# A change to a kernel

A Trainium2 kernel in raw Bass. Each change is traced through the code before it is run; then its result is given, and at the end why.

## The inputs

From the reference program:

~~~python
kernel_name = 'mk_dlrm_tower_d1_rec_r8_c9d72b'
~~~

The reference program's inputs, by name, type and shape:

~~~text
dense_ctx: float32 [1024, 16]
ids: int32 [1024, 39]
tbl_0: float32 [1000, 16]
tbl_1: float32 [1000, 16]
tbl_2: float32 [1250, 16]
tbl_3: float32 [125000, 16]
tbl_4: float32 [12500, 16]
tbl_5: float32 [1000, 16]
tbl_6: float32 [12500, 16]
tbl_7: float32 [1250, 16]
tbl_8: float32 [1000, 16]
tbl_9: float32 [1250, 16]
tbl_10: float32 [1250, 16]
tbl_11: float32 [1000, 16]
tbl_12: float32 [1000, 16]
tbl_13: float32 [125000, 16]
tbl_14: float32 [1000, 16]
tbl_15: float32 [1250, 16]
tbl_16: float32 [125000, 16]
tbl_17: float32 [1000, 16]
tbl_18: float32 [1250, 16]
tbl_19: float32 [125000, 16]
tbl_20: float32 [1000, 16]
tbl_21: float32 [12500, 16]
tbl_22: float32 [1000, 16]
tbl_23: float32 [1250, 16]
tbl_24: float32 [1250, 16]
tbl_25: float32 [12500, 16]
tbl_26: float32 [1250, 16]
tbl_27: float32 [125000, 16]
tbl_28: float32 [125000, 16]
tbl_29: float32 [125000, 16]
tbl_30: float32 [12500, 16]
tbl_31: float32 [1250, 16]
tbl_32: float32 [125000, 16]
tbl_33: float32 [125000, 16]
tbl_34: float32 [1000, 16]
tbl_35: float32 [1000, 16]
tbl_36: float32 [125000, 16]
tbl_37: float32 [1250, 16]
tbl_38: float32 [12500, 16]
W_top1: float32 [272, 512]
b_top1: float32 [512]
W_top2: float32 [512, 256]
b_top2: float32 [256]
W_top3: float32 [256, 1]
L0_rec_w0: float32 [1521, 128]
L0_rec_b0: float32 [128]
L0_rec_w1: float32 [4992, 128]
L0_rec_b1: float32 [128]
L0_rec_w2: float32 [4992, 128]
L0_rec_b2: float32 [128]
~~~

## The kernel

This version passes the check below.

~~~python
from contextlib import ExitStack
import numpy as np
import concourse.bass as bass
from concourse import mybir
ALU = mybir.AluOpType
ACT = mybir.ActivationFunctionType
F32 = mybir.dt.float32
F32R = mybir.dt.float32r
I32 = mybir.dt.int32
P = 128
F = 39
D = 16
S = 128
BATCH = 1024
POINTS = BATCH * D
BLOCK_SAMPLES = P // D
QBLOCKS = 4
QPOINTS = QBLOCKS * P
QUADS = POINTS // QPOINTS
QSAMPLES = QBLOCKS * BLOCK_SAMPLES
SEGQ = 8
SEGMENTS = QUADS // SEGQ
SEGB = SEGQ * QSAMPLES
DISTS = F // 2 + 1
DT = 3
TILES = -(-DISTS // DT)
ROWS = DT * F
LAST_ROWS = (DISTS - (TILES - 1) * DT) * F
GROUPS = 10
GW = 4 * S
FX = F + 1
RING = 5
PARTS = P // F
LROWS = PARTS * F
LOOKUPS = -(-QSAMPLES // PARTS)
H1, H2 = 512, 256
ACT_GROUPS = (0, 2, 4, 5, 7, 9)
DVE_GROUPS = {1: 0, 3: 2, 6: 5, 8: 7}
SLOT = {0: 0, 4: 1, 2: 2, 5: 3, 7: 4, 9: 5}
NA, ND, SLOTS = len(ACT_GROUPS), len(DVE_GROUPS), len(SLOT)
STORED = 16 * 2 * PARTS
CHAIN = 4
LOOKS = (range(0), range(0, 2), range(2, 8), range(8, LOOKUPS))
POOL_SPLIT = ()
DVE_SPLIT = (4, 5, 6)
SPLIT = POOL_SPLIT + DVE_SPLIT
NSPLIT = len(SPLIT)
LATER = ((5,), (6,), (), (), (), (), (), ())
FIRST_LOOKS = 5
EARLY = 5
XD_AHEAD = QBLOCKS
def bass_dlrm_cin_tower(nc, t):
    with ExitStack() as ctx:
        def sb(name, shape, dt=F32):
            return ctx.enter_context(nc.sbuf_tensor(name, shape, dt))
        def psum(name, shape):
            return ctx.enter_context(nc.psum_tensor(name, shape, F32))
        def sem(name):
            return ctx.enter_context(nc.semaphore(name))
        ident = sb("ident", [P, P])
        mask = sb("mask", [P, BLOCK_SAMPLES])
        idx = sb("idx", [LROWS, QUADS * LOOKUPS], I32)
        idx_raw = sb("idx_raw", [LROWS, QUADS * LOOKUPS], I32)
        idx_now = sb("idx_now", [LROWS, LOOKUPS], I32)
        base = sb("base", [LROWS, 1])
        looked = sb("looked", [LROWS, LOOKUPS, D])
        fields = sb("fields", [ROWS, QPOINTS])
        pairs = sb("pairs", [P, TILES, QPOINTS])
        pairs_h = sb("pairs_h", [P, NSPLIT, QPOINTS], F32R)
        pairs_l = sb("pairs_l", [P, NSPLIT, QPOINTS], F32R)
        w0 = sb("w0", [ROWS, TILES, S])
        w0t = sb("w0t", [ROWS, TILES, S])
        w0h = sb("w0h", [ROWS, NSPLIT, S], F32R)
        w0l = sb("w0l", [ROWS, NSPLIT, S], F32R)
        w1h = sb("w1h", [P, F * S], F32R)
        w1l = sb("w1l", [P, F * S], F32R)
        w2 = sb("w2", [P, F, S])
        b0 = sb("b0", [P, 1])
        b2 = sb("b2", [P, 1])
        b2x = sb("b2x", [P, 1])
        x = sb("x", [P, QBLOCKS, FX])
        vh = sb("vh", [P, QPOINTS], F32R)
        vl = sb("vl", [P, QPOINTS], F32R)
        m = sb("m", [P, 2, SLOTS, GW])
        r = sb("r", [P, 2, SLOTS // 2, GW])
        y = sb("y", [P, 2, S])
        xd = sb("xd", [P, XD_AHEAD, FX, BLOCK_SAMPLES])
        g = sb("g", [P, FX, SEGB])
        z1 = sb("z1", [P, BATCH])
        z2 = sb("z2", [P, BATCH])
        bt1 = sb("bt1", [P, H1 // P])
        bt2 = sb("bt2", [P, H2 // P])
        wt3 = sb("wt3", [P, H2 // P])
        w1raw = g[:].rearrange("p i b -> p (i b)")[:, 0:F * S]
        idx_f = r[0:LROWS, 0, 0, 0:QUADS * LOOKUPS]
        wt1 = pairs[:, 0:2, :]
        wt2 = pairs[:, 2:4, :].rearrange("p a (c n) -> p (a c) n", n=H2)
        wt1d = pairs[0:D, 4, :]
        dense = pairs[0:D, 5:7, :]
        hidden = m[:].rearrange("p a c n -> p (a c) n")
        h1 = hidden[:, 0:8, :].rearrange("p (a f) n -> p a f n", a=2)
        h2 = hidden[:, 8:12, :].rearrange("p (a f) n -> p a f n", a=2)
        out_row = r[0:1, 0, 0:2, :]
        pt = psum("pt", [P, RING, GW])
        pv = psum("pv", [P, QPOINTS])
        pg = psum("pg", [P, GW])
        px = psum("px", [P, GW])
        pxt = px[:, 0:QBLOCKS * F].rearrange("p (c i) -> p c i", i=F)
        pz = px[:, SEGB:2 * SEGB]
        idx_in = sem("idx_in")
        consts_in = sem("consts_in")
        w0_in = sem("w0_in")
        w1_in = sem("w1_in")
        w2_in = sem("w2_in")
        mlp_in = sem("mlp_in")
        prep = sem("prep")
        idx_ready = sem("idx_ready")
        w0_ready = sem("w0_ready")
        w0h_ready = sem("w0h_ready")
        w0l_ready = sem("w0l_ready")
        w1h_ready = sem("w1h_ready")
        w1l_ready = sem("w1l_ready")
        b2_ready = sem("b2_ready")
        idx_staged = sem("idx_staged")
        looked_up = sem("looked_up")
        xt_stored = sem("xt_stored")
        fields_in = sem("fields_in")
        pairs_in = [sem(f"pairs_in{i}") for i in range(TILES)]
        pairs_ready = sem("pairs_ready")
        pairs_rounded = sem("pairs_rounded")
        pool_split = sem("pool_split")
        dve_split = sem("dve_split")
        pairs_used = sem("pairs_used")
        xt_turned = sem("xt_turned")
        x_one = sem("x_one")
        x_ready = sem("x_ready")
        vh_ready = sem("vh_ready")
        vl_ready = sem("vl_ready")
        t_ready = sem("t_ready")
        act_scaled = sem("act_scaled")
        dve_scaled = sem("dve_scaled")
        pool_added = sem("pool_added")
        chain = sem("chain")
        xd_ready = sem("xd_ready")
        g_made = sem("g_made")
        g_kept = sem("g_kept")
        l2_done = sem("l2_done")
        z_kept = sem("z_kept")
        z1_kept = sem("z1_kept")
        h_made = sem("h_made")
        h_kept = sem("h_kept")
        out_done = sem("out_done")
        xt_dram = t["xt"]
        block = ctx.enter_context(nc.Block())
        @block.sync
        def _(sp):
            sp.dma_start(idx_raw[:], t["ids"]).then_inc(idx_in, 16)
            sp.dma_start(base[:], t["base"]).then_inc(idx_in, 16)
            sp.dma_start(w0[:], t["w0"]).then_inc(w0_in, 16)
            sp.dma_start(w0t[:], t["w0t"]).then_inc(w0_in, 16)
            sp.dma_start(ident[:], t["ident"]).then_inc(consts_in, 16)
            sp.dma_start(mask[:], t["mask"]).then_inc(consts_in, 16)
            sp.dma_start(b0[:], t["b0"]).then_inc(consts_in, 16)
            sp.dma_start(b2[:], t["b2"]).then_inc(consts_in, 16)
            sp.dma_start(w1raw.rearrange("p (i s) -> p i s", s=S), t["w1"].rearrange("(i j) s -> j i s", j=S)).then_inc(w1_in, 16)
            for half in range(2):
                sp.dma_start(m[:, half, SLOT[GROUPS - 1], 3 * S:4 * S], t["b1"].partition_broadcast(P)).then_inc(consts_in, 16)
            def store(q):
                sp.wait_ge(looked_up, (q + 1) * (16 * LOOKUPS))
                for part in range(PARTS):
                    n = min(LOOKUPS, QSAMPLES - part * LOOKUPS)
                    src = looked[part * F:(part + 1) * F, 0:n, :].rearrange("f c d -> f (c d)")
                    for copy in range(2):
                        dst = xt_dram[copy * F:(copy + 1) * F, bass.ds(q * QPOINTS + part * (LOOKUPS * D), n * D)]
                        sp.dma_start(dst, src).then_inc(xt_stored, 16)
            def rows_of(q, first, step, n):
                return bass.AP(tensor=xt_dram.tensor, offset=q * QPOINTS + first * POINTS,
                               ap=[[step * POINTS, n], [POINTS, F], [1, QPOINTS]])
            def load(q):
                sp.wait_ge(xt_stored, (q + 1) * STORED)
                sp.wait_ge(pairs_ready, q * TILES + 1)
                sp.wait_ge(xt_turned, q + 1)
                sp.dma_start(fields[:], rows_of(q, 0, 0, DT)).then_inc(fields_in, 16)
                for tile in range(TILES):
                    sp.wait_ge(pairs_used, q * TILES + tile + 1)
                    n = DT if tile < TILES - 1 else LAST_ROWS // F
                    sp.dma_start(pairs[0:n * F, tile, :], rows_of(q, tile * DT, 1, n)).then_inc(pairs_in[tile], 16)
            store(0)
            load(0)
            store(1)
            load(1)
            sp.dma_start(w2[:], t["w2"].rearrange("(i j) s -> j i s", j=S)).then_inc(w2_in, 16)
            sp.dma_start(bt1[:], t["bt1"]).then_inc(mlp_in, 16)
            sp.dma_start(bt2[:], t["bt2"]).then_inc(mlp_in, 16)
            sp.dma_start(wt3[:], t["wt3"]).then_inc(mlp_in, 16)
            with sp.Fori(2, QUADS) as q:
                store(q)
                load(q)
            sp.wait_ge(pairs_used, (QUADS + 1) * TILES)
            sp.dma_start(wt1, t["wt1"].rearrange("(c p) n -> p c n", p=P)).then_inc(mlp_in, 16)
            sp.dma_start(wt1d, t["wt1d"]).then_inc(mlp_in, 16)
            sp.dma_start(dense.rearrange("p a n -> p (a n)"), t["dense"]).then_inc(mlp_in, 16)
            sp.dma_start(wt2, t["wt2"].rearrange("(c p) n -> p c n", p=P)).then_inc(mlp_in, 16)
            sp.wait_ge(h_kept, 2 * (H1 + H2) // P + 2)
            sp.dma_start(t["out"], out_row.rearrange("p a n -> p (a n)")).then_inc(out_done, 16)
            sp.wait_ge(out_done, 16)
        @block.gpsimd
        def _(pool):
            pool.sem_inc(pool_added, 4)
            pool.wait_ge(idx_ready, 1)
            def stage(q, first=False):
                if not first:
                    pool.wait_ge(xt_stored, q * STORED)
                nc.gpsimd.tensor_copy(idx_now[:], idx[:, bass.ds(q * LOOKUPS, LOOKUPS)]).then_inc(idx_staged, 1)
            def lookups(which):
                for n in which:
                    nc.gpsimd.indirect_dma_start(
                        out=looked[:, n, :], out_offset=None, in_=t["tables"],
                        in_offset=bass.IndirectOffsetOnAxis(ap=idx_now[:, n:n + 1], axis=0),
                    ).then_inc(looked_up, 16)
            def diagonal(q, c):
                b = q * QBLOCKS + c
                pool.wait_ge(x_ready, q * 2 + (3 if c < 3 else 4))
                pool.wait_ge(g_made, b + 1)
                nc.gpsimd.tensor_tensor(
                    xd[:, c, :, :], x[:, c, :].unsqueeze(2).to_broadcast([P, FX, BLOCK_SAMPLES]),
                    mask[:].unsqueeze(1).to_broadcast([P, FX, BLOCK_SAMPLES]), ALU.mult).then_inc(xd_ready, 1)
            def add(q, c):
                par, b = c % 2, q * QBLOCKS + c
                pool.wait_ge(act_scaled, b * NA + NA + 4)
                pool.wait_ge(dve_scaled, b * ND + ND + 3)
                pool.wait_ge(chain, b * CHAIN + 2)
                nc.gpsimd.tensor_tensor(r[:, par, 0:2, :], m[:, par, 0:2, :], m[:, par, 2:4, :], ALU.add).then_inc(pool_added, 1)
                pool.wait_ge(pool_added, b * 2 + 5)
                nc.gpsimd.tensor_tensor(r[:, par, 0, :], r[:, par, 0, :], r[:, par, 1, :], ALU.add).then_inc(pool_added, 1)
            def split_pairs(q):
                for tile in POOL_SPLIT:
                    j = SPLIT.index(tile)
                    pool.wait_ge(pairs_rounded, (q - 1) * NSPLIT + j + 1)
                    nc.gpsimd.tensor_tensor(pairs_l[0:ROWS, j, :], pairs[0:ROWS, tile, :], pairs_h[0:ROWS, j, :].bitcast(F32),
                                            ALU.subtract).then_inc(pool_split, 1)
            for q in range(3):
                stage(q, first=(q == 0))
                pool.wait_ge(idx_staged, q + 1)
                lookups(range(LOOKUPS if q < 2 else FIRST_LOOKS))
            pool.wait_ge(consts_in, 96)
            pool.wait_ge(x_one, 1)
            def quad(q, look, more=True):
                for c in range(QBLOCKS):
                    diagonal(q, c)
                    if look and c == 1:
                        pool.wait_ge(idx_staged, q + 4)
                    add(q, c)
                    if look and c == 0:
                        stage(q + 3)
                    if look:
                        lookups(LOOKS[c])
                    if more and c == 1:
                        split_pairs(q + 1)
            for c in range(QBLOCKS):
                diagonal(0, c)
                if c == 2:
                    pool.wait_ge(idx_staged, 4)
                add(0, c)
                if c == 0:
                    lookups(range(FIRST_LOOKS, LOOKUPS))
                if c == 1:
                    stage(3)
                if c == 2:
                    lookups(range(LOOKUPS))
                if c == 1:
                    split_pairs(1)
            with pool.Fori(1, QUADS - 3) as q:
                quad(q, True)
            with pool.Fori(QUADS - 3, QUADS - 1) as q:
                quad(q, False)
            quad(QUADS - 1, False, more=False)
        @block.tensor
        def _(pe):
            pe.sem_inc(g_made, XD_AHEAD)
            pe.sem_inc(pairs_used, TILES)
            pe.sem_inc(xt_turned, 1)
            def layer0(q, split, between=None):
                pe.wait_ge(fields_in, (q + 1) * 16)
                pe.wait_ge(x_ready, q * 2 + 2)
                for c in range(QBLOCKS):
                    n = ROWS if c == 0 else F
                    mm = pe.transpose(px[:, c * F:c * F + n], fields[0:n, c * P:(c + 1) * P], ident[0:n, 0:n])
                mm.then_inc(xt_turned, 1)
                pe.wait_ge(vl_ready, q * 2 + 2)
                for tile in range(TILES):
                    if tile == 3 and between:
                        between()
                    rows = ROWS if tile < TILES - 1 else LAST_ROWS
                    whole = pairs[0:rows, tile, :]
                    start, stop = tile == 0, tile == TILES - 1
                    if split and tile in SPLIT:
                        j = SPLIT.index(tile)
                        if tile in POOL_SPLIT:
                            pe.wait_ge(pool_split, (q - 1) * len(POOL_SPLIT) + POOL_SPLIT.index(tile) + 1)
                        else:
                            pe.wait_ge(dve_split, (q - 1) * len(DVE_SPLIT) + DVE_SPLIT.index(tile) + 1)
                        pe.matmul(pv[:, :], w0h[0:rows, j, :], pairs_h[0:rows, j, :], start=start, stop=False)
                        pe.matmul(pv[:, :], w0l[0:rows, j, :], pairs_h[0:rows, j, :], start=False, stop=False)
                        mm = pe.matmul(pv[:, :], w0h[0:rows, j, :], pairs_l[0:rows, j, :], start=False, stop=stop)
                    else:
                        pe.wait_ge(pairs_ready, q * TILES + tile + 2)
                        mm = pe.matmul(pv[:, :], w0[0:rows, tile, :], whole, start=start, stop=stop)
                    mm.then_inc(pairs_used, 1)
            def layer1(q, c, between=None):
                b = q * QBLOCKS + c
                pe.wait_ge(vh_ready, q * 2 + (3 if c < 3 else 4))
                pe.wait_ge(vl_ready, q * 2 + (3 if c < 3 else 4))
                pts = slice(c * P, (c + 1) * P)
                for n in range(GROUPS):
                    if n == RING and between:
                        between()
                    last = (n + RING) % GROUPS
                    before = b if n >= RING else b - 1
                    if last in ACT_GROUPS:
                        pe.wait_ge(act_scaled, before * NA + NA + ACT_GROUPS.index(last) + 1)
                    else:
                        pe.wait_ge(dve_scaled, before * ND + ND + list(DVE_GROUPS).index(last) + 1)
                    cols = slice(n * GW, min((n + 1) * GW, F * S))
                    w = cols.stop - cols.start
                    out = pt[:, n % RING, 0:w]
                    pe.matmul(out, vh[:, pts], w1h[:, cols], start=True, stop=False)
                    pe.matmul(out, vh[:, pts], w1l[:, cols], start=False, stop=False)
                    pe.matmul(out, vl[:, pts], w1h[:, cols], start=False, stop=True).then_inc(t_ready, 1)
            def gram(q, c):
                par, b = c % 2, q * QBLOCKS + c
                pe.wait_ge(chain, b * CHAIN + 3 * CHAIN)
                pe.wait_ge(xd_ready, b + 1)
                pe.wait_ge(g_kept, b + 1)
                pe.matmul(pg[:, 0:FX * BLOCK_SAMPLES], y[:, par, :],
                          xd[:, c, :, :].rearrange("p i b -> p (i b)"), start=True, stop=True).then_inc(g_made, 1)
            def layer2(seg, more):
                pe.wait_ge(w2_in, 16)
                pe.wait_ge(g_kept, (seg + 1) * (SEGQ * QBLOCKS) + 1)
                pe.wait_ge(z_kept, seg + 1)
                if more:
                    pe.wait_ge(x_ready, (seg + 1) * (SEGQ * 2) + 4)
                for i in range(F):
                    mm = pe.matmul(pz, w2[:, i, :], g[:, i, :], start=(i == 0), stop=(i == F - 1))
                mm.then_inc(l2_done, 1)
            def hidden1(half):
                cols = slice(half * 512, (half + 1) * 512)
                for f in range(H1 // P):
                    out = pt[:, f, :]
                    fs = slice(f * P, (f + 1) * P)
                    if half:
                        pe.wait_ge(h_kept, f + 1)
                    pe.matmul(out, wt1[:, 0, fs], z1[:, cols], start=True, stop=False)
                    pe.matmul(out, wt1[:, 1, fs], z2[:, cols], start=False, stop=False)
                    pe.matmul(out, wt1d[:, fs], dense[:, half, :], start=False, stop=True).then_inc(h_made, 1)
            def quad(q, more):
                layer1(q, 2, lambda: gram(q, 0))
                if more:
                    layer0(q + 1, True, lambda: gram(q, 1))
                    layer1(q, 3, lambda: gram(q, 2))
                    layer1(q + 1, 0)
                    layer1(q + 1, 1, lambda: gram(q, 3))
                else:
                    layer1(q, 3, lambda: gram(q, 1))
                    gram(q, 2)
                    pe.wait_ge(mlp_in, 7 * 16)
                    pe.wait_ge(z_kept, SEGMENTS)
                    pe.wait_ge(z1_kept, SEGMENTS - 1)
                    pe.wait_ge(act_scaled, (QUADS * QBLOCKS + 1) * NA)
                    pe.wait_ge(dve_scaled, (QUADS * QBLOCKS + 1) * ND)
                    hidden1(0)
                    gram(q, 3)
            pe.wait_ge(consts_in, 96)
            pe.wait_ge(w0_ready, 1)
            layer0(0, False)
            pe.wait_ge(w1h_ready, 1)
            pe.wait_ge(w1l_ready, 1)
            layer1(0, 0)
            layer1(0, 1)
            pe.wait_ge(w0l_ready, 1)
            with pe.Fori(0, SEGMENTS - 1) as seg:
                with pe.Fori(0, SEGQ) as k:
                    quad(seg * SEGQ + k, True)
                layer2(seg, True)
            with pe.Fori(QUADS - SEGQ, QUADS - 1) as q:
                quad(q, True)
            quad(QUADS - 1, False)
            layer2(SEGMENTS - 1, False)
            pe.wait_ge(z_kept, SEGMENTS + 1)
            pe.wait_ge(z1_kept, SEGMENTS)
            hidden1(1)
            kept = 2 * H1 // P
            for half in range(2):
                for f in range(H2 // P):
                    pe.wait_ge(h_kept, kept)
                    out = pt[:, 2 * half + f, :]
                    for c in range(H1 // P):
                        mm = pe.matmul(out, wt2[:, c, f * P:(f + 1) * P], h1[:, half, c, :],
                                       start=(c == 0), stop=(c == H1 // P - 1))
                    mm.then_inc(h_made, 1)
            kept += 2 * H2 // P
            for half in range(2):
                pe.wait_ge(h_kept, kept)
                out = (pv if half else pg)[0:1, :]
                for c in range(H2 // P):
                    mm = pe.matmul(out, wt3[:, c:c + 1], h2[:, half, c, :], start=(c == 0), stop=(c == H2 // P - 1))
                mm.then_inc(h_made, 1)
        @block.scalar
        def _(act):
            act.sem_inc(act_scaled, NA)
            act.sem_inc(g_kept, 1)
            act.sem_inc(z_kept, 1)
            act.sem_inc(x_ready, 2)
            act.sem_inc(vh_ready, 2)
            act.wait_ge(consts_in, 96)
            nc.scalar.activation(b2x[:], b2[:], ACT.Copy, scale=float(D)).then_inc(b2_ready, 1)
            act.wait_ge(w1_in, 16)
            nc.scalar.activation(w1h[:], w1raw, ACT.Copy).then_inc(w1h_ready, 1)
            act.wait_ge(w0_ready, 1)
            nc.scalar.activation(w0h[:], w0[:, SPLIT[0]:SPLIT[0] + NSPLIT, :], ACT.Copy).then_inc(w0h_ready, 1)
            def keep_x(q, part, first=False):
                blocks = slice(0, 3) if part == 0 else slice(3, 4)
                before = q * QBLOCKS - 1 + part
                act.wait_ge(xt_turned, q + 2)
                if not first:
                    act.wait_ge(dve_scaled, before * ND + ND)
                    act.wait_ge(xd_ready, before)
                    act.wait_ge(act_scaled, before * NA + NA)
                nc.scalar.activation(x[:, blocks, 0:F], pxt[:, blocks, :], ACT.Copy).then_inc(x_ready, 1)
            def keep_v(q, part, first=False):
                pts = slice(0, 3 * P) if part == 0 else slice(3 * P, 4 * P)
                before = q * QBLOCKS - 1 + part
                act.wait_ge(pairs_used, (q + 2) * TILES)
                if not first:
                    act.wait_ge(t_ready, before * GROUPS)
                act.wait_ge(vl_ready, q * 2 + part + 2)
                nc.scalar.activation(vh[:, pts], pv[:, pts], ACT.Identity, bias=b0[:, 0:1]).then_inc(vh_ready, 1)
            def round_pairs(q, tiles):
                for tile in tiles:
                    rows = ROWS if tile < TILES - 1 else LAST_ROWS
                    act.wait_ge(pairs_ready, q * TILES + tile + 2)
                    nc.scalar.activation(pairs_h[0:rows, SPLIT.index(tile), :], pairs[0:rows, tile, :],
                                         ACT.Copy).then_inc(pairs_rounded, 1)
            def scale(q, c, groups=ACT_GROUPS):
                par, b = c % 2, q * QBLOCKS + c
                if 0 in groups:
                    act.wait_ge(x_ready, q * 2 + (3 if c < 3 else 4))
                    act.wait_ge(pool_added, b * 2 + 1)
                    act.wait_ge(chain, b * CHAIN + 1)
                for n in groups:
                    act.wait_ge(t_ready, b * GROUPS + n + 1)
                    fs = range(4 * n, min(4 * n + 4, F))
                    for i in fs:
                        s = slice((i % 4) * S, (i % 4 + 1) * S)
                        ins = nc.scalar.activation(m[:, par, SLOT[n], s], pt[:, n % RING, s], ACT.Copy, scale=x[:, c, i:i + 1])
                    ins.then_inc(act_scaled, 1)
            def keep_g(q, c, k):
                b = q * QBLOCKS + c
                act.wait_ge(g_made, b + XD_AHEAD + 1)
                nc.scalar.activation(g[:, :, bass.ds(k * QSAMPLES + c * BLOCK_SAMPLES, BLOCK_SAMPLES)],
                                     pg[:, 0:FX * BLOCK_SAMPLES].rearrange("p (i b) -> p i b", i=FX),
                                     ACT.Copy).then_inc(g_kept, 1)
            made = [0]
            def keep_hidden(hid, bias, bank, half):
                for f in range(hid.shape[2]):
                    made[0] += 1
                    act.wait_ge(h_made, made[0])
                    nc.scalar.activation(hid[:, half, f, :], pt[:, bank + f, :], ACT.Relu, bias=bias[:, f:f + 1]).then_inc(h_kept, 1)
            def quad(q, k, more, ahead=True):
                scale(q, 2)
                keep_g(q, 0, k)
                if more:
                    round_pairs(q + 1, SPLIT)
                    keep_g(q, 1, k)
                    scale(q, 3, ACT_GROUPS[0:2])
                    keep_x(q + 1, 0)
                    keep_v(q + 1, 0)
                    scale(q, 3, ACT_GROUPS[2:])
                    keep_g(q, 2, k)
                    scale(q + 1, 0)
                    keep_x(q + 1, 1)
                    scale(q + 1, 1)
                    keep_g(q, 3, k)
                    keep_v(q + 1, 1)
                else:
                    scale(q, 3)
                    keep_g(q, 1, k)
                    keep_g(q, 2, k)
                    act.wait_ge(mlp_in, 7 * 16)
                    act.wait_ge(pool_added, QUADS * QBLOCKS * 2 + 2)
                    act.wait_ge(chain, (QUADS * QBLOCKS + 1) * CHAIN)
                    keep_hidden(h1, bt1, 0, 0)
                    keep_g(q, 3, k)
            def keep_z(seg):
                act.wait_ge(g_kept, (seg + 1) * (SEGQ * QBLOCKS) + 1)
                nc.scalar.activation(z1[:, bass.ds(seg * SEGB, SEGB)], g[:, F, :], ACT.Copy).then_inc(z1_kept, 1)
                act.wait_ge(l2_done, seg + 1)
                nc.scalar.activation(z2[:, bass.ds(seg * SEGB, SEGB)], pz, ACT.Identity, bias=b2x[:, 0:1]).then_inc(z_kept, 1)
            act.wait_ge(x_one, 1)
            for part in range(2):
                keep_x(0, part, first=True)
                keep_v(0, part, first=True)
            act.wait_ge(b2_ready, 1)
            scale(0, 0)
            scale(0, 1)
            with act.Fori(0, SEGMENTS - 1) as seg:
                with act.Fori(0, SEGQ) as k:
                    quad(seg * SEGQ + k, k, True)
                keep_z(seg)
            with act.Fori(QUADS - SEGQ, QUADS - 2) as q:
                quad(q, q - (QUADS - SEGQ), True)
            quad(QUADS - 2, SEGQ - 2, True, ahead=False)
            quad(QUADS - 1, SEGQ - 1, False)
            keep_z(SEGMENTS - 1)
            keep_hidden(h1, bt1, 0, 1)
            for half in range(2):
                keep_hidden(h2, bt2, 2 * half, half)
            for half in range(2):
                act.wait_ge(h_made, 2 * (H1 + H2) // P + 1 + half)
                nc.scalar.activation(out_row[:, half, :], (pv if half else pg)[0:1, :], ACT.Copy).then_inc(h_kept, 1)
        @block.vector
        def _(dve):
            dve.sem_inc(dve_scaled, ND)
            dve.sem_inc(chain, 2 * CHAIN)
            dve.sem_inc(pairs_ready, 1)
            dve.sem_inc(vl_ready, 2)
            nc.vector.memset(x[:, :, F:FX], 1.0).then_inc(x_one, 1)
            dve.wait_ge(idx_in, 32)
            nc.vector.tensor_copy(idx_f, idx_raw[:]).then_inc(prep, 1)
            dve.wait_ge(prep, 1)
            nc.vector.tensor_scalar(idx[:], idx_f, base[:, 0:1], None, ALU.add).then_inc(idx_ready, 1)
            dve.wait_ge(w0_in, 32)
            nc.vector.tensor_tensor(w0[:], w0[:], w0t[:], ALU.add).then_inc(w0_ready, 1)
            dve.wait_ge(w1h_ready, 1)
            nc.vector.tensor_tensor(w1l[:], w1raw, w1h[:].bitcast(F32), ALU.subtract).then_inc(w1l_ready, 1)
            dve.wait_ge(w0h_ready, 1)
            nc.vector.tensor_tensor(w0l[:], w0[:, SPLIT[0]:SPLIT[0] + NSPLIT, :], w0h[:].bitcast(F32), ALU.subtract).then_inc(w0l_ready, 1)
            def product(q, tile):
                n = DT if tile < TILES - 1 else LAST_ROWS // F
                dve.wait_ge(fields_in, (q + 1) * 16)
                dve.wait_ge(pairs_in[tile], (q + 1) * 16)
                nc.vector.tensor_tensor(pairs[0:n * F, tile, :], pairs[0:n * F, tile, :], fields[0:n * F, :],
                                        ALU.mult).then_inc(pairs_ready, 1)
            def split_pairs(q):
                for tile in DVE_SPLIT:
                    rows = ROWS if tile < TILES - 1 else LAST_ROWS
                    j = SPLIT.index(tile)
                    dve.wait_ge(pairs_rounded, (q - 1) * NSPLIT + j + 1)
                    nc.vector.tensor_tensor(pairs_l[0:rows, j, :], pairs[0:rows, tile, :], pairs_h[0:rows, j, :].bitcast(F32),
                                            ALU.subtract).then_inc(dve_split, 1)
            def split_v(q, part):
                pts = slice(0, 3 * P) if part == 0 else slice(3 * P, 4 * P)
                dve.wait_ge(vh_ready, q * 2 + part + 3)
                nc.vector.scalar_tensor_tensor(out=vl[:, pts], in0=pv[:, pts], scalar=b0[:, 0:1], in1=vh[:, pts].bitcast(F32),
                                               op0=ALU.add, op1=ALU.subtract).then_inc(vl_ready, 1)
            def scale(q, c, j):
                par, b = c % 2, q * QBLOCKS + c
                n, onto = list(DVE_GROUPS.items())[j]
                if j == 0:
                    dve.wait_ge(x_ready, q * 2 + (3 if c < 3 else 4))
                dve.wait_ge(act_scaled, b * NA + NA + ACT_GROUPS.index(onto) + 1)
                dve.wait_ge(t_ready, b * GROUPS + n + 1)
                for i in range(4):
                    s = slice(i * S, (i + 1) * S)
                    ins = nc.vector.scalar_tensor_tensor(
                        out=m[:, par, SLOT[onto], s], in0=pt[:, n % RING, s], scalar=x[:, c, 4 * n + i:4 * n + i + 1],
                        in1=m[:, par, SLOT[onto], s], op0=ALU.mult, op1=ALU.add)
                ins.then_inc(dve_scaled, 1)
            def add(q, c, step):
                par, b = c % 2, q * QBLOCKS + c
                rr = r[:, par, :, :]
                if step == 0:
                    dve.wait_ge(act_scaled, b * NA + 2 * NA)
                    dve.wait_ge(dve_scaled, b * ND + 2 * ND)
                    out, a, o = rr[:, 2, :], m[:, par, 4, :], m[:, par, 5, :]
                elif step == 1:
                    dve.wait_ge(pool_added, b * 2 + 6)
                    dve.wait_ge(chain, b * CHAIN + 2 * CHAIN + step)
                    out, a, o = rr[:, 2, :], rr[:, 2, :], rr[:, 0, :]
                else:
                    dve.wait_ge(chain, b * CHAIN + 2 * CHAIN + step)
                if step == 2:
                    out, a, o = rr[:, 2, 0:2 * S], rr[:, 2, 0:2 * S], rr[:, 2, 2 * S:4 * S]
                if step == 3:
                    dve.wait_ge(g_made, b + XD_AHEAD - 1)
                    out, a, o = y[:, par, :], rr[:, 2, 0:S], rr[:, 2, S:2 * S]
                nc.vector.tensor_tensor(out, a, o, ALU.add).then_inc(chain, 1)
            def scale_and_add(q, c, q_before, c_before):
                for j in range(ND):
                    scale(q, c, j)
                    add(q_before, c_before, j)
            def quad(q, more, products):
                scale_and_add(q, 2, q, 1)
                if more:
                    split_pairs(q + 1)
                    for step in range(max(CHAIN, EARLY)):
                        if step < CHAIN:
                            add(q, 2, step)
                        if step < EARLY and products:
                            product(q + 2, step)
                    for j in range(ND):
                        scale(q, 3, j)
                        if j == 1:
                            split_v(q + 1, 0)
                        if products:
                            for tile in LATER[j]:
                                product(q + 2, tile)
                    for j in range(ND):
                        scale(q + 1, 0, j)
                        add(q, 3, j)
                        if products:
                            for tile in LATER[ND + j]:
                                product(q + 2, tile)
                    scale_and_add(q + 1, 1, q + 1, 0)
                    split_v(q + 1, 1)
                else:
                    scale_and_add(q, 3, q, 2)
                    for step in range(CHAIN):
                        add(q, 3, step)
            for tile in range(TILES):
                product(0, tile)
            split_v(0, 0)
            split_v(0, 1)
            dve.wait_ge(consts_in, 96)
            for j in range(ND):
                scale(0, 0, j)
            for j in range(ND):
                scale(0, 1, j)
                add(0, 0, j)
                product(1, j)
            for tile in range(ND, TILES):
                product(1, tile)
            with dve.Fori(0, QUADS - 2) as q:
                quad(q, True, True)
            quad(QUADS - 2, True, False)
            quad(QUADS - 1, False, False)
def _pair_rows():
    direct = -np.ones((DT, F, TILES), np.int64)
    swapped = direct.copy()
    for k in range(DISTS):
        tile, kk = divmod(k, DT)
        for i in range(F):
            j = (i + k) % F
            direct[kk, i, tile] = i * F + j
            if k:
                swapped[kk, i, tile] = j * F + i
    return direct.reshape(ROWS, TILES), swapped.reshape(ROWS, TILES)
def kernel(**inputs):
    import concourse.bacc as _bacc
    from concourse.bass_utils import run_bass_kernel_spmd as _run
    def at(name):
        return np.asarray(inputs[name])
    tables = [at(f"tbl_{f}") for f in range(F)]
    starts = np.cumsum([0] + [tb.shape[0] for tb in tables[:-1]])
    assert starts[-1] + tables[-1].shape[0] < 1 << 24
    w0 = at("L0_rec_w0")
    w0x = np.concatenate([w0, np.zeros((1, S), w0.dtype)])
    direct, swapped = _pair_rows()
    ids = np.zeros((QUADS, PARTS * LOOKUPS, F), np.int32)
    ids[:, 0:QSAMPLES] = at("ids").reshape(QUADS, QSAMPLES, F)
    ids = ids.reshape(QUADS, PARTS, LOOKUPS, F).transpose(1, 3, 0, 2)
    arrays = {
        "tables": np.concatenate(tables),
        "ids": ids.reshape(LROWS, QUADS * LOOKUPS),
        "base": np.tile(starts, PARTS).astype(np.float32).reshape(LROWS, 1),
        "ident": np.eye(P, dtype=np.float32),
        "mask": np.repeat(np.eye(BLOCK_SAMPLES, dtype=np.float32), D, axis=0),
        "w0": w0x[direct],
        "w0t": w0x[swapped],
        "w1": at("L0_rec_w1"),
        "w2": at("L0_rec_w2"),
        "b0": at("L0_rec_b0").reshape(S, 1),
        "b1": at("L0_rec_b1").reshape(S),
        "b2": at("L0_rec_b2").reshape(S, 1),
        "dense": at("dense_ctx").T,
        "wt1": at("W_top1")[0:2 * S],
        "wt1d": at("W_top1")[2 * S:],
        "wt2": at("W_top2"),
        "wt3": at("W_top3").reshape(H2 // P, P).T,
        "bt1": at("b_top1").reshape(H1 // P, P).T,
        "bt2": at("b_top2").reshape(H2 // P, P).T,
    }
    arrays = {k: np.ascontiguousarray(a) for k, a in arrays.items()}
    nc = _bacc.Bacc("TRN2", target_bir_lowering=False, num_devices=1)
    t = {k: nc.dram_tensor(k + "_dram", a.shape, mybir.dt.from_np(a.dtype), kind="ExternalInput").ap()
         for k, a in arrays.items()}
    t["out"] = nc.dram_tensor("out_dram", (1, BATCH), F32, kind="ExternalOutput").ap()
    t["xt"] = nc.dram_tensor("xt_dram", (2 * F, POINTS), F32, kind="Internal").ap()
    bass_dlrm_cin_tower(nc, t)
    res = _run(nc, [{k + "_dram": a for k, a in arrays.items()}], core_ids=[0])
    return res.results[0]["out_dram"].reshape(BATCH, 1)
~~~

## The check

Each version is built for the chip and then run in the instruction-level simulator with its race detector on. The run must end, and the outputs must be finite and agree with the reference within bounds. A version can fail by a data race, a semaphore race, a deadlock, NaN or inf, wrong values, a read of memory that it has not written, or a refusal by the build. The simulator fills memory that was never written with NaN and refuses most reads of bytes that still belong to an earlier tile. The race detector takes semaphore waits and drains, with what follows from them, as order. Queue order serves between TensorE's matmuls and transposes, except in the row-tile case below; on another engine it does not order a compute instruction's write after an earlier compute instruction's read, whatever the distance. It also counts as data races, when nothing orders them, two engines on one PSUM bank and 32-partition quadrant, reads included; two matmuls from different row tiles of one tiling mode into one bank and quadrant; and two Pool instructions in which different Q7 cores both read or both write the same 16 partitions, the cores being counted from each operand's start partition. A wait on an engine's compute instruction covers its earlier compute instructions. Most reads of SBUF or PSUM bytes last written under another tensor's name are refused, padding included.

## Change 1, to the kernel above

~~~diff
--- before.py
+++ after.py
@@ -46,7 +46,7 @@
 SPLIT = POOL_SPLIT + DVE_SPLIT
 NSPLIT = len(SPLIT)
 LATER = ((5,), (6,), (), (), (), (), (), ())
-FIRST_LOOKS = 5
+FIRST_LOOKS = 9
 EARLY = 5
 XD_AHEAD = QBLOCKS
 def bass_dlrm_cin_tower(nc, t):
@@ -64,6 +64,7 @@
         idx_now = sb("idx_now", [LROWS, LOOKUPS], I32)
         base = sb("base", [LROWS, 1])
         looked = sb("looked", [LROWS, LOOKUPS, D])
+        looked1 = sb("looked1", [LROWS, LOOKUPS, D])
         fields = sb("fields", [ROWS, QPOINTS])
         pairs = sb("pairs", [P, TILES, QPOINTS])
         pairs_h = sb("pairs_h", [P, NSPLIT, QPOINTS], F32R)
@@ -165,7 +166,7 @@
             sp.dma_start(w1raw.rearrange("p (i s) -> p i s", s=S), t["w1"].rearrange("(i j) s -> j i s", j=S)).then_inc(w1_in, 16)
             for half in range(2):
                 sp.dma_start(m[:, half, SLOT[GROUPS - 1], 3 * S:4 * S], t["b1"].partition_broadcast(P)).then_inc(consts_in, 16)
-            def store(q):
+            def store(q, looked=looked):
                 sp.wait_ge(looked_up, (q + 1) * (16 * LOOKUPS))
                 for part in range(PARTS):
                     n = min(LOOKUPS, QSAMPLES - part * LOOKUPS)
@@ -187,7 +188,7 @@
                     sp.dma_start(pairs[0:n * F, tile, :], rows_of(q, tile * DT, 1, n)).then_inc(pairs_in[tile], 16)
             store(0)
             load(0)
-            store(1)
+            store(1, looked1)
             load(1)
             sp.dma_start(w2[:], t["w2"].rearrange("(i j) s -> j i s", j=S)).then_inc(w2_in, 16)
             sp.dma_start(bt1[:], t["bt1"]).then_inc(mlp_in, 16)
@@ -208,15 +209,14 @@
         def _(pool):
             pool.sem_inc(pool_added, 4)
             pool.wait_ge(idx_ready, 1)
-            def stage(q, first=False):
-                if not first:
-                    pool.wait_ge(xt_stored, q * STORED)
+            def stage(q):
+                pool.wait_ge(xt_stored, q * STORED)
                 nc.gpsimd.tensor_copy(idx_now[:], idx[:, bass.ds(q * LOOKUPS, LOOKUPS)]).then_inc(idx_staged, 1)
-            def lookups(which):
+            def lookups(which, rows=idx_now, looked=looked):
                 for n in which:
                     nc.gpsimd.indirect_dma_start(
                         out=looked[:, n, :], out_offset=None, in_=t["tables"],
-                        in_offset=bass.IndirectOffsetOnAxis(ap=idx_now[:, n:n + 1], axis=0),
+                        in_offset=bass.IndirectOffsetOnAxis(ap=rows[:, n:n + 1], axis=0),
                     ).then_inc(looked_up, 16)
             def diagonal(q, c):
                 b = q * QBLOCKS + c
@@ -239,17 +239,18 @@
                     pool.wait_ge(pairs_rounded, (q - 1) * NSPLIT + j + 1)
                     nc.gpsimd.tensor_tensor(pairs_l[0:ROWS, j, :], pairs[0:ROWS, tile, :], pairs_h[0:ROWS, j, :].bitcast(F32),
                                             ALU.subtract).then_inc(pool_split, 1)
-            for q in range(3):
-                stage(q, first=(q == 0))
-                pool.wait_ge(idx_staged, q + 1)
-                lookups(range(LOOKUPS if q < 2 else FIRST_LOOKS))
+            lookups(range(LOOKUPS), idx[:, 0:LOOKUPS])
+            lookups(range(LOOKUPS), idx[:, LOOKUPS:2 * LOOKUPS], looked1)
+            quad2 = idx[:, 2 * LOOKUPS:3 * LOOKUPS]
+            pool.wait_ge(xt_stored, STORED)
+            lookups(range(FIRST_LOOKS), quad2)
             pool.wait_ge(consts_in, 96)
             pool.wait_ge(x_one, 1)
             def quad(q, look, more=True):
                 for c in range(QBLOCKS):
                     diagonal(q, c)
                     if look and c == 1:
-                        pool.wait_ge(idx_staged, q + 4)
+                        pool.wait_ge(idx_staged, q + 1)
                     add(q, c)
                     if look and c == 0:
                         stage(q + 3)
@@ -260,10 +261,10 @@
             for c in range(QBLOCKS):
                 diagonal(0, c)
                 if c == 2:
-                    pool.wait_ge(idx_staged, 4)
+                    pool.wait_ge(idx_staged, 1)
                 add(0, c)
                 if c == 0:
-                    lookups(range(FIRST_LOOKS, LOOKUPS))
+                    lookups(range(FIRST_LOOKS, LOOKUPS), quad2)
                 if c == 1:
                     stage(3)
                 if c == 2:
@@ -624,12 +625,12 @@
             dve.wait_ge(consts_in, 96)
             for j in range(ND):
                 scale(0, 0, j)
+                product(1, j)
             for j in range(ND):
                 scale(0, 1, j)
                 add(0, 0, j)
-                product(1, j)
-            for tile in range(ND, TILES):
-                product(1, tile)
+                if ND + j < TILES:
+                    product(1, ND + j)
             with dve.Fori(0, QUADS - 2) as q:
                 quad(q, True, True)
             quad(QUADS - 2, True, False)
~~~

### Trace

1. The hunks, in the order of the diff.
   - `FIRST_LOOKS` goes from 5 to 9. This sets how quad 2's 11 lookups are split.
   - A new SBUF tensor `looked1`, [117, 11, 16] F32, is added.
   - `store` takes a `looked` argument, and `store(1, looked1)` reads the new tensor.
   - `stage` loses its `first` flag. `lookups` takes the offset rows and the destination.
   - The Pool prologue loses three stages and their `idx_staged` waits. Quads 0, 1 and 2 take offsets straight from `idx`, with one `xt_stored` wait before quad 2.
   - `idx_staged` targets become `q + 1` and 1. The late lookups of quad 2 read `quad2`.
   - The DVE prologue moves `product(1, j)` for tiles 0 to 3 into the `scale(0, 0, j)` loop, and tiles 4 to 6 into the next one.

2. Constants: QSAMPLES = 32, PARTS = 3, LOOKUPS = 11, LROWS = 117, STORED = 16·2·3 = 96, QUADS = 32, TILES = 7, ND = 4. `FIRST_LOOKS = 9` leaves `range(9, 11)` for after `add(0, 0)`, so quad 2 still gets 11 lookups in all.

3. Space: `looked1` adds 11·16·4 = 704 bytes per partition. The large items are g 40,960, m 24,576, w1h, w1l and w2 59,904 together, pairs 14,336, r 12,288 and pairs_h/pairs_l 12,288. With the rest, the total comes to about 200,572 bytes. The usable space is about 208 KiB, so more than 12,000 bytes remain.

4. Are the bytes of `looked1` written before they are read? `lookups(range(LOOKUPS), idx[:, LOOKUPS:2 * LOOKUPS], looked1)` writes n = 0..10 on all 117 rows. `store(1, looked1)` reads 11, 11 and 10 columns of the three parts. Every byte read has a writer under that name; when the read may begin is left to step 7.

5. Offsets from `idx`: DVE writes `idx` with `.then_inc(idx_ready, 1)`, and Pool runs `pool.wait_ge(idx_ready, 1)` before any lookup. The operand `rows[:, n:n + 1]` is [117, 1] int32 in SBUF, the same form as the `idx_now` slice had, and nothing rewrites `idx`. Columns 0..10, 11..21 and 22..32 belong to quads 0, 1 and 2.

6. Staging counts: `stage(3)` is now the first stage and gives 1. `pool.wait_ge(idx_staged, 1)` stands at c = 2, ahead of `lookups(range(LOOKUPS))`. In the loop at q = 1, `stage(4)` gives 2 and the wait is `q + 1` = 2. At q = 28, `stage(31)` gives 29 and the wait is 29. Overwriting `idx_now` at `stage(4)` follows `xt_stored` 384, hence `store(3)`, hence quad 3's lookups. The counts agree.

7. Is the semaphore `looked_up` still unambiguous? `store(0)` begins with `sp.wait_ge(looked_up, (q + 1) * (16 * LOOKUPS))`, that is 176. Each lookup carries `.then_inc(looked_up, 16)`.
   - Before the change, `stage(1)` waited `xt_stored` 96. That came from `store(0)`'s DMAs, which are issued only after 176 had been reached. No lookup of quad 1 could be in flight while SP waited for 176.
   - Now the two lines stand back to back: `lookups(range(LOOKUPS), idx[:, 0:LOOKUPS])`, then `lookups(range(LOOKUPS), idx[:, LOOKUPS:2 * LOOKUPS], looked1)`. No wait lies between them, so 22 DMAs, worth 352, can be in flight on one semaphore.

8. Does anything order quad 0's completions before quad 1's? Both sets go out on the Pool queue. The Trainium skill's page "DMA: Bandwidth & Descriptors" says nothing orders DMAs across the 16 engines. It also says that when two DMAs in flight share a semaphore, a wait meant for the earlier one can pass on the later one's increments. It asks for one semaphore per in-flight slot.
   - An example: ten lookups of quad 0 land (160), the eleventh has posted 8 of 16, and quad 1's first has posted 8. The value is 176 and `store(0)` reads `looked[:, 10, :]` before it has landed.
   - The separate buffer removes the overwrite but not the ambiguous wait.

9. The same fault appears one quad later. `pool.wait_ge(xt_stored, STORED)` proves only that quad 0 is stored. Then nine lookups of quad 2 go out while quad 1's may still be in flight, and `store(1, looked1)` waits for 352, which quad 2's increments can help to reach. Overwriting `looked` by quad 2 is itself safe: all six stores of quad 0 are needed for 96, and `store(1)` is issued only after `load(0)` has waited for the same 96.

10. Does the DVE move deadlock? `product(1, 0)` waits for `fields_in` 32 and `pairs_in[0]` 32. `load(1)` needs `xt_stored` 192, `pairs_ready` 8 (1 plus seven products of quad 0), `xt_turned` 2, and `pairs_used` 8 to 14. All of these come from `layer0(0, False)` and earlier DVE work, none from `scale(0, 0, j)`. `store(1)` needs lookups that Pool issues before any `diagonal`. There is no cycle.

11. Product coverage: the first loop does tiles 0..3. In the second, `if ND + j < TILES` gives tiles 4, 5 and 6. The order 0..6 is kept, so `pairs_ready` values 9..15 still name the same tiles for ACT's `round_pairs(1, SPLIT)` and for PE's waits. Each product follows its own load through `pairs_in`.

12. Weighing: space, staging counts, offsets and the DVE move all hold. The one fault is `looked_up`, shared by lookups of quads 0 and 1 in flight together and awaited at 176, then again at 352 with quad 2. The issue pattern is fixed, so the ambiguity exists on every schedule, and it is met first at `store(0)`. A data race on `looked` would be its consequence, but the wait that different increments can meet is the direct form. A semaphore race is forecast; the remaining doubt is whether the detector takes completions on one Pool queue as ordered.

Verdict before the run: it fails with a semaphore race (chance of passing: 9 in 100).

### Result

The version failed with a semaphore race.

~~~text
SemaphoreRace: SP (I-64) waits for semaphore $115 looked_up >= 176, which can be met by Pool (I-233) (incremented it to 16), Pool (I-236) (incremented it to 32), Pool (I-239) (incremented it to 48), Pool (I-242) (incremented it to 64), Pool (I-245) (incremented it to 80), Pool (I-248) (incremented it to 96), Pool (I-251) (incremented it to 112), Pool (I-254) (incremented it to 128), Pool (I-257) (incremented it to 144), Pool (I-260) (incremented it to 160), Pool (I-263) (incremented it to 176) and also by Pool (I-266) (incremented it to 192), Pool (I-269) (incremented it to 208), Pool (I-272) (incremented it to 224), Pool (I-275) (incremented it to 240), Pool (I-278) (incremented it to 256), Pool (I-281) (incremented it to 272), Pool (I-284) (incremented it to 288), Pool (I-287) (incremented it to 304), Pool (I-290) (incremented it to 320), Pool (I-293) (incremented it to 336), Pool (I-2
~~~

## Trying a fix

Steps 7 to 9 found this fault. Pool I-233 to I-263 are quad 0's 11 lookups, and I-266 onward, up to where the message is cut, are likely quad 1's. Giving quad 1 its own semaphore cures both the wait for 176 and step 9's wait for 352.

~~~diff
--- before.py
+++ after.py
@@ -125,4 +125,5 @@
         idx_staged = sem("idx_staged")
         looked_up = sem("looked_up")
+        looked_up1 = sem("looked_up1")
         xt_stored = sem("xt_stored")
         fields_in = sem("fields_in")
@@ -167,6 +168,6 @@
             for half in range(2):
                 sp.dma_start(m[:, half, SLOT[GROUPS - 1], 3 * S:4 * S], t["b1"].partition_broadcast(P)).then_inc(consts_in, 16)
-            def store(q, looked=looked):
-                sp.wait_ge(looked_up, (q + 1) * (16 * LOOKUPS))
+            def store(q, times, looked=looked, landed=looked_up):
+                sp.wait_ge(landed, times * (16 * LOOKUPS))
                 for part in range(PARTS):
                     n = min(LOOKUPS, QSAMPLES - part * LOOKUPS)
@@ -187,7 +188,7 @@
                     n = DT if tile < TILES - 1 else LAST_ROWS // F
                     sp.dma_start(pairs[0:n * F, tile, :], rows_of(q, tile * DT, 1, n)).then_inc(pairs_in[tile], 16)
-            store(0)
+            store(0, 1)
             load(0)
-            store(1, looked1)
+            store(1, 1, looked1, looked_up1)
             load(1)
             sp.dma_start(w2[:], t["w2"].rearrange("(i j) s -> j i s", j=S)).then_inc(w2_in, 16)
@@ -196,5 +197,5 @@
             sp.dma_start(wt3[:], t["wt3"]).then_inc(mlp_in, 16)
             with sp.Fori(2, QUADS) as q:
-                store(q)
+                store(q, q)
                 load(q)
             sp.wait_ge(pairs_used, (QUADS + 1) * TILES)
@@ -213,10 +214,10 @@
                 pool.wait_ge(xt_stored, q * STORED)
                 nc.gpsimd.tensor_copy(idx_now[:], idx[:, bass.ds(q * LOOKUPS, LOOKUPS)]).then_inc(idx_staged, 1)
-            def lookups(which, rows=idx_now, looked=looked):
+            def lookups(which, rows=idx_now, looked=looked, landed=looked_up):
                 for n in which:
                     nc.gpsimd.indirect_dma_start(
                         out=looked[:, n, :], out_offset=None, in_=t["tables"],
                         in_offset=bass.IndirectOffsetOnAxis(ap=rows[:, n:n + 1], axis=0),
-                    ).then_inc(looked_up, 16)
+                    ).then_inc(landed, 16)
             def diagonal(q, c):
                 b = q * QBLOCKS + c
@@ -241,5 +242,5 @@
                                             ALU.subtract).then_inc(pool_split, 1)
             lookups(range(LOOKUPS), idx[:, 0:LOOKUPS])
-            lookups(range(LOOKUPS), idx[:, LOOKUPS:2 * LOOKUPS], looked1)
+            lookups(range(LOOKUPS), idx[:, LOOKUPS:2 * LOOKUPS], looked1, looked_up1)
             quad2 = idx[:, 2 * LOOKUPS:3 * LOOKUPS]
             pool.wait_ge(xt_stored, STORED)
~~~

Quad 1 alone raises `looked_up1` to 176. Quad 2's lookups follow `xt_stored` 96, so they come after `store(0)` has passed `looked_up` 176. From quad 2 on, `store(q, q)` waits for q times 176, matching quad 0 plus quads 2 to q, and each `stage` keeps the next quad behind the previous store. The new counts and one more semaphore are the risk, besides a hidden fault in the moved products; both look small. Chance of passing: 90 in 100.

The patched version passed the check.

The patch cures the fault: each wait on `looked_up` or `looked_up1` now counts its own batch and the earlier ones on that semaphore, and every lookup on that semaphore that it does not count is ordered after it. It keeps the 22 lookups in flight together, `FIRST_LOOKS = 9` and the moved products, and costs one more semaphore. The pass covers the hunks together, so it proves none of them alone, and the patched version was not run on a chip. The try called I-266 onward likely quad 1's; the printed order of the Pool code bears that out.

## Why change 1 failed

The rule that decides the case is that an increment outside a wait's count that can help to meet the wait in place of those counted races unless it is ordered after the wait or after the increments counted. The Trainium skill's page "DMA: Bandwidth & Descriptors" reports stale reads on trn2 from two DMAs in flight on one semaphore, so the hazard exists on the chip too. In the original kernel `stage(1)` waited for `xt_stored` 96, which held quad 1's lookups behind `store(0)`.

The trace in hindsight. Steps 7 and 8 decided it, and both hold. Step 10 says that all four of its counts come from `layer0(0, False)` and earlier DVE work, but `xt_stored` 192 comes from SP's own stores; its finding of no deadlock stands.

The result settles the doubt in step 12: for the wait on `looked_up`, the detector does not take the increments of these lookups as ordered merely because they are issued on the Pool queue.

Step 9's second ambiguity, at 352, is not in the printed part of the message. The patched version lacks it: `store(1, 1, looked1, looked_up1)` waits for 176 on a semaphore that only quad 1 increments. Quad 2's lookups follow `store(0, 1)` through `xt_stored` 96, and quad 3's follow the store of quad 2 through the wait for 288 in `stage(3)`, so the waits for 176 and 352 on `looked_up` are unambiguous as well.

To carry over. When a change lets a second batch of DMAs be issued before the wait for the first batch has been met, check whether both increment the same semaphore. A second buffer alone does not settle that: give the second batch its own semaphore, order its increments after the wait or after the counted increments, or let the wait count both batches.
